# A change to a kernel

A Trainium2 kernel in raw Bass. Each change is traced through the code before it is run; then its result is given, and at the end why.

## The kernel

This version passes the check below. Parts that the changes do not touch are left out, as marked.

~~~python
from contextlib import ExitStack
import concourse.bass as bass
from concourse import mybir
F32 = mybir.dt.float32
F32R = mybir.dt.float32r
F16 = mybir.dt.float16
I32 = mybir.dt.int32
ALU = mybir.AluOpType
ACT = mybir.ActivationFunctionType
AX_X = mybir.AxisListType.X
P = 128
BATCH, SEQ, D = 32, 128, 256
VOCAB = 32000
CAT = 384
KC = CAT // P
HALVES = D // P
RES = 8
GROUPS = BATCH * SEQ // (P * RES)
GTOK = P * RES
BLK = 512
STATES = 16
HS = 512
HR = 256
# ... lines 24 to 26 left out
CH = 16
NQ = D // CH
TRIGHT, TLEFT = 4, 6
TRING = TRIGHT + TLEFT
# ... lines 31 to 45 left out
def tower(nc, ids, table, small, rows, w_a, w_b, w_e, kernel_rows, h_rows, out):
    ctx = ExitStack()
    with ctx:
        _tower(nc, ctx, ids, table, small, rows, w_a, w_b, w_e, kernel_rows, h_rows, out)
def _tower(nc, ctx, ids, table, small, rows, w_a, w_b, w_e, kernel_rows, h_rows, out):
    def sem(name):
        return ctx.enter_context(nc.semaphore(name))
    def sb(stack, name, shape, dt, side):
        return stack.enter_context(nc.sbuf_tensor(name, shape, dt, side=side))
    R, L = "right", "left"
    v_sb = sb(ctx, "v_sb", [P, HALVES, BATCH * SEQ], F32, R)
    w2_hi = sb(ctx, "w2_hi", [P, HALVES, D], F32R, R)
    w2_lo = sb(ctx, "w2_lo", [P, HALVES, D], F32R, R)
    bias_e = sb(ctx, "bias_e", [P, RES, D], F32, R)
    bias_row = sb(ctx, "bias_row", [P, 2, D], F32, R)
    w2_bias = bias_row[:, 0:1, :]
    vec = sb(ctx, "vec", [P, NSMALL], F32, R)
    ident = sb(ctx, "ident", [P, P], F32, R)
    stat = sb(ctx, "stat", [P, 4, 6], F32, R)
    mv = sb(ctx, "mv", [P, 4, 2], F32, R)
    rstd = sb(ctx, "rstd", [P, 4], F32, R)
    shift = sb(ctx, "shift", [P, 4], F32, R)
    minus_half = sb(ctx, "minus_half", [P, 1], F32, R)
    zero = sb(ctx, "zero", [P, 1], F32, R)
    warm_out = sb(ctx, "warm_out", [P, 2], F32, R)
    mid_bias = sb(ctx, "mid_bias", [P, HALVES], F32, R)
# ... lines 72 to 79 left out
    raw_w2 = flat[:, raw_at + (KC + 5) * D:raw_at + (KC + 7) * D]
    k_sum = flat[:, raw_at + (KC + 4) * D:raw_at + (KC + 5) * D].rearrange("p (h t) -> p h t", t=SEQ)
    mem_a = ExitStack()
    cat = sb(mem_a, "cat", [P, RES, CAT], F32, L)
    k_row = sb(mem_a, "k_row", [P, YLEN, 2, 2], F16, L)
    abar = sb(mem_a, "abar", [P, 7, HALVES * STATES], F32, L)
    catT_hi = sb(mem_a, "catT_hi", [P, 2, KC, P], F32R, L)
    catT_lo = sb(mem_a, "catT_lo", [P, 2, KC, P], F32R, L)
    proj_hi = sb(mem_a, "proj_hi", [P, KC, D], F32R, L)
    proj_lo = sb(mem_a, "proj_lo", [P, KC, D], F32R, L)
    hn = sb(mem_a, "hn", [P, 4, D], F32, L)
    h_ring = sb(mem_a, "h_ring", [P, 4, D], F32, L)
    hnT = sb(mem_a, "hnT", [P, 2, 2, HALVES, GTOK], F32R, L)
    hnT_hi, hnT_lo = hnT[:, :, 0, :, :], hnT[:, :, 1, :, :]
    x_pad = sb(mem_a, "x_pad", [P, 2, 4, SEQ + 2], F32, L)
    x_mid = sb(mem_a, "x_mid", [P, 2, 4, SEQ], F32, L)
    x_sil = sb(mem_a, "x_sil", [P, 4, 4, SEQ], F32, L)
    wv_hi = sb(mem_a, "wv_hi", [P, 2, HALVES, D], F32R, L)
    wv_lo = sb(mem_a, "wv_lo", [P, 2, HALVES, D], F32R, L)
    x_ids = sb(mem_a, "x_ids", [P, GROUPS, RES], I32, L)
    mask = sb(mem_a, "mask", [P, GROUPS, RES], F32, L)
    mem_a.close()
    mem_t = ExitStack()
    toep_l = sb(mem_t, "toep_l", [P, TLEFT, PAIRS, SEQ, 2, 2], F16, L)
    mem_t.close()
    zc_hi = sb(ctx, "zc_hi", [P, GROUPS, HALVES, P], F32R, L)
# ... lines 106 to 117 stand in the diff
    ssm_mem.close()
    h2_sb = sb(ctx, "h2_sb", [P, 2, GROUPS, D], F32, R)
    h2n = sb(ctx, "h2n", [P, 4, D], F32, R)
    h2nT_hi = sb(ctx, "h2nT_hi", [P, 2, HALVES, BLK], F32R, R)
    h2nT_lo = sb(ctx, "h2nT_lo", [P, 2, HALVES, BLK], F32R, R)
    hid_hi = sb(ctx, "hid_hi", [P, 4, BLK], F32R, R)
    hid_lo = sb(ctx, "hid_lo", [P, 4, BLK], F32R, R)
    act_out = sb(ctx, "act_out", [P, 4, BLK], F32, R)
    o_sb = sb(ctx, "o_sb", [P, 2, GROUPS, D], F32, R)
    ex_hi, ex_lo = [ex0_hi, ex1_hi], [ex0_lo, ex1_lo]
    ps = [ctx.enter_context(nc.psum_tensor(f"ps{i}", [P, BLK], F32)) for i in range(8)]
    CATP, EMBP, HNP, XP, MM = ps[0:2], ps[2:4], ps[4], ps[5], ps[6:8]
# ... lines 130 to 132 left out
    rows_in = sem("rows_in")
# ... lines 134 to 144 left out
    bias_scaled = sem("bias_scaled")
# ... lines 146 to 165 left out
    mm_done = sem("mm_done")
# ... lines 167 to 169 left out
    conv_done = sem("conv_done")
    sil_done = sem("sil_done")
    x_turned = sem("x_turned")
    x_hi_done = sem("x_hi_done")
    x_lo_done = sem("x_lo_done")
    toep_in = [sem(f"toep_in{s}") for s in range(TRING)]
    ssm_done = sem("ssm_done")
    y_low = sem("y_low")
# ... lines 178 to 184 stand in the diff
    ex_hi_done = sem("ex_hi_done")
    ex_done = sem("ex_done")
    h_back = [sem(f"h_back{s}") for s in range(2)]
    h_biased = sem("h_biased")
    zc_hi_done = sem("zc_hi_done")
    zc_lo_done = sem("zc_lo_done")
    w2_done = sem("w2_done")
    h2_done = sem("h2_done")
# ... lines 193 to 210 left out
    def f32(ap):
        return ap.bitcast(F32)
    def need(eng, signal, count, passed=None, value=1):
        if isinstance(count, int):
            if count > 0:
                eng.wait_ge(signal, count)
            return
        if passed is not None:
            eng.compute_val(count)
            eng.wait_ge(passed, value)
        eng.wait_ge(signal, count)
    def phase_a(i):
        def there(back):
            return 0 <= i - back < GROUPS if isinstance(i, int) else True
        out_ = []
        def add(name, back, index):
            if there(back):
                out_.append((name, i - back if back else i, index))
        def behind(name, r, lag, positions=range(RES)):
            at = (r - 3 - lag) % RES
            if at in positions:
                add(name, 1 if r >= 3 + lag else 2, positions.index(at))
        for r in range(RES):
            add("cat", 0, r)
            behind("out", r, 1)
            back, pair = (0, r - 3) if r >= 3 else (1, RES - 2)
            first_group = isinstance(i, int) and i == back
            def add_norm():
                if r % 2:
                    add("norm", back, pair)
                    add("norm", back, pair + 1)
            if not first_group:
                add_norm()
            add("emb", 0, r - 1) if r else add("emb", 1, RES - 1)
            add("stats", 0, r - 1) if r else add("stats", 1, RES - 1)
            add("aggr", 0, r - 1) if r else add("aggr", 1, RES - 1)
# ... lines 247 to 249 left out
            if r % 2 == 0:
                add("eps", 0, r - 2) if r else add("eps", 1, RES - 2)
            behind("conv_right", r, 1, X1_AT)
            if r in (0, 2):
                add("hn", 1, 2 + r // 2)
            if r in (4, 6):
                add("hn", 0, (r - 4) // 2)
            behind("x", r, 3, X1_AT)
            behind("silu", r, 2, X1_AT)
            add("mm", 2, 5 + r) if r < 3 else add("mm", 1, r - 3)
        return out_
    def need_hn(eng, i, r):
        if isinstance(i, int) and i <= 0:
# ... lines 263 to 278 left out
    BIAS_STEPS = 1 + 2 * RES
    def hn_bank():
        return HNP[:, :].rearrange("c (r h p) -> c h p r", r=2, h=HALVES)
    def hnT_at(t, i, pair):
        v = t[:, bass.ds(i & 1, 1), :, :].rearrange("c o h (p r) -> c (o h) p r", r=RES)
# ... lines 284 to 286 left out
    def x_at(t, i, u):
        k, half = u // 2, u % 2
        return t[:, half * P:(half + 1) * P, bass.ds(8 * i + 4 * k, 4)]
    def toep(q):
        slot = q % TRING
        return toep_r[:, slot, :, :, :, :] if slot < TRIGHT else toep_l[:, slot - TRIGHT, :, :, :, :]
    def y_part(q, bank, w):
        v = ps[2 * (q % 2) + bank][:, :].rearrange("t (c w b) -> t b w c", w=2, b=BATCH)
        return v[:, :, w, :]
    def y_at(q, bank):
        first = q * CH + bank * CH // 2
        return y_sb[:, :, first:first + CH // 2]
    def yt_bank(u):
        return ps[4 * (1 - u // 8) + u % 4]
    def tr2_bank(e, g):
# ... lines 302 to 322 stand in the diff
        sp.dma_start(x_ids[:, :, :], ids.rearrange("(g p r) -> p g r", p=P, r=RES)).then_inc(ids_in, 16)
        sp.dma_start(vec[:, :], small).then_inc(vec_in, 16)
        sp.dma_start(raw_a[:, 0:KC * D], w_a[:, 0:KC * D]).then_inc(wa_in, 16)
        def h_store(i, r):
            need(sp, h_done, RES * i + r + 1, ids_in, 16)
            sp.dma_start(h_rows[slot_of(r), :, bass.ds(i, 1), :].rearrange("p o c -> p (o c)"),
                         h_ring[:, r % 4, :]).then_inc(h_stored[r % 4], 16)
        def h_load(e, par):
            sp.dma_start(h_in[:, par, :, :],
                         h_rows[bass.ds(e, 1), :, :, :].rearrange("o p g c -> (o p) g c")).then_inc(h_back[par], 16)
        def toep_part(q, h, t):
            src = bass.AP(kernel_rows.tensor, q * PAIRS * 2 * YLEN + 2 * (h * HALF + t),
                          [[2, HALF], [2 * YLEN, PAIRS], [1, 2 * (SEQ - t)]])
            dst = toep(q)[h::2, :, t:, :, :].rearrange("p j t c w -> p j (t c w)").bitcast(F32)
            sp.dma_start(dst, src).then_inc(toep_in[q % TRING], 16)
        def toep_load(q):
            toep_part(q, 0, HALF if q >= TRING else 0)
            toep_part(q, 1, 0)
# ... lines 341 to 346 stand in the diff
                sp.dma_start(raw_a[:, KC * D:], w_a[:, KC * D:]).then_inc(wa_in, 16)
                piece_in(0)
        sp.dma_start(bias_row[:, 0:1, :], bass.AP(rows.tensor, D, [[0, P], [D, 1], [1, D]])).then_inc(rows_in, 16)
        sp.dma_start(bias_e[:, :, :], bass.AP(rows.tensor, 2 * D, [[0, P], [D, RES], [1, D]])).then_inc(rows_in, 16)
        for i in range(1, GROUPS - 1):
            for r in range(RES):
                h_store(i, r)
        last = GROUPS - 1
        h_store(last, 0)
        sp.wait_ge(k_out, 16)
        sp.wait_ge(wv_lo_done, 2)
# ... lines 358 to 362 left out
        sp.wait_ge(w_lo_done[1], 1)
        toep_load(3)
        h_store(last, 3)
        sp.wait_ge(cat_tr, RES * last + 6)
# ... lines 367 to 369 left out
        sp.wait_ge(emb_done, RES * last + 7)
        toep_load(5)
        h_store(last, 6)
        h_store(last, 7)
        toep_load(6)
        sp.wait_ge(hn_turned, 4 * GROUPS)
        for s in range(4):
            sp.wait_ge(h_stored[s], 16 * 2 * GROUPS)
        toep_load(7)
# ... lines 379 to 387 stand in the diff
            dst = out.rearrange("(g p r) c -> r p g c", p=P, r=RES)
            sp.dma_start(dst[bass.ds(r, 1), :, :, :].rearrange("o p g c -> (o p) g c"),
                         o_sb[:, par, :, :]).then_inc(stored[par], 16)
# ... lines 391 to 408 stand in the diff
        h_load(3, 1)
        with sp.Fori(0, 2) as i:
            store(2 * i + 1, 1)
            h_load(2 * i + 4, 0)
            store(2 * i + 2, 0)
            h_load(2 * i + 5, 1)
        store(RES - 3, 1)
        store(RES - 2, 0)
        dst = out.rearrange("(g p r) c -> r p g c", p=P, r=RES)[3 * (RES - 1) % RES]
        for g in range(GROUPS):
            sp.wait_ge(o_done, GROUPS * (RES - 1) + g + 1)
            sp.dma_start(dst[:, g, :], o_sb[:, 1, g, :]).then_inc(stored[1], 16)
        sp.wait_ge(stored[0], 16 * RES // 2)
        sp.wait_ge(stored[1], 16 * (RES // 2 - 1 + GROUPS))
    @block.gpsimd
    def _(pool):
# ... lines 425 to 429 left out
        def gather(i, r):
# ... lines 431 to 437 left out
            pool.indirect_dma_start(cat[:, r, :], None, table,
                                    bass.IndirectOffsetOnAxis(ap=x_ids[:, i, r:r + 1], axis=0),
                                    bounds_check=VOCAB - 1, oob_is_err=False).then_inc(gathered[r], 16)
        def power_pair(n, m):
            pool.wait_ge(eps_done, n // 2 + 1)
            nc.gpsimd.tensor_tensor(rstd[:, m:m + 2], rstd[:, m:m + 2], minus_half[:, :].broadcast_to([P, 2]),
# ... lines 444 to 452 left out
        def double(k, first, n_states):
            n = 1 << k
            at = slice(first, first + n_states)
            by = abar[:, k, at].rearrange("p (s o) -> p s o", o=1).broadcast_to([P, n_states, n])
            k_link(nc.gpsimd.tensor_tensor(power[:, at, n:2 * n], power[:, at, 0:n], by, ALU.mult))
        def fold(half, first, width, keep):
            at = half * STATES + first
            k_link(nc.gpsimd.tensor_tensor(power[:, at:at + width, :], power[:, at:at + width, :],
                                           power[:, at + keep:at + keep + width, :], ALU.add))
        def kernel_step(n):
# ... lines 463 to 478 left out
            elif n == 26:
                k_link(nc.gpsimd.tensor_tensor(k_sum[:, :, :], halves[:, :, 0, :], halves[:, :, 1, :], ALU.add))
            elif n == 27:
                k_link(nc.gpsimd.tensor_tensor(k_sum[:, :, 0], k_sum[:, :, 0], vec[:, C_D:C_D + 2], ALU.add))
# ... lines 483 to 485 left out
            else:
                k_link(nc.gpsimd.tensor_tensor(row_lo, k_sum[:, :, :], row_hi, ALU.subtract))
# ... lines 488 to 490 left out
        def piece_lo(n):
            src, hi, lo, _, _, _, _, _ = PIECES[n]
            pool.wait_ge(w_hi_done, n + 1)
            nc.gpsimd.tensor_tensor(lo, src, f32(hi), ALU.subtract).then_inc(w_lo_done[1], 1)
        def wv_part(m):
            pool.wait_ge(wa_hi, 2)
            nc.gpsimd.tensor_tensor(wv_lo[:, m, :, :].rearrange("p k n -> p (k n)"),
                                    raw_a[:, (KC + 2 * m) * D:(KC + 2 * m + 2) * D],
                                    f32(wv_hi[:, m, :, :].rearrange("p k n -> p (k n)")),
                                    ALU.subtract).then_inc(wv_lo_done, 1)
        def group(i):
            for r in range(RES):
                if i == GROUPS - 1 and r == 0:
                    piece_lo(0)
# ... lines 505 to 520 left out
        for r in range(1, LEAD):
            gather(0, r)
        for i in range(GROUPS):
            group(i)
        power_pair(RES * GROUPS - 2, (RES - 2) % 4)
        steps = 0
        def link(ins):
            nonlocal steps
# ... lines 529 to 542 stand in the diff
                           w_e[bass.ds(x, 1), :, :, :].rearrange("o p k n -> (o p) k n")).then_inc(ex_in[par], 16)
        def expert_split(n, par, times):
            to = 1 - par
            need(pool, ex_in[par], 16 * times - 16, half_set)
            nc.gpsimd.tensor_copy(ex_hi[to][:, :, :], stage[:, 2 * par:2 * par + 2, :]).then_inc(ex_hi_done, 1)
            need(pool, ex_hi_done, n - 1, half_set)
            nc.gpsimd.tensor_tensor(ex_lo[to][:, :, :], stage[:, 2 * par:2 * par + 2, :], f32(ex_hi[to][:, :, :]),
                                    ALU.subtract).then_inc(ex_done, 1)
            need(pool, ex_done, n - 1, half_set)
        def mixer_lo(e, g):
            need(pool, zc_hi_done, GROUPS * e + g + 1, half_set)
            nc.gpsimd.tensor_tensor(zc_lo[:, g, :, :], z_cols(e, g), f32(zc_hi[:, g, :, :]),
                                    ALU.subtract).then_inc(zc_lo_done, 1)
        def mixer_bias(e, par, g):
            need(pool, h2n_done, GROUPS * e + g + 1, half_set)
            at = h2_sb[:, par, g, :]
            nc.gpsimd.tensor_tensor(at, at, bias_e[:, bass.ds(e, 1), :].rearrange("p o c -> p (o c)"),
                                    ALU.add).then_inc(h2_biased, 1)
        def mixer_1():
# ... lines 562 to 568 stand in the diff
                    mixer_bias(0, 0, g + 2)
                    mixer_lo(1, g + 2)
            add_w2_bias(0, 2)
            for g in range(GROUPS):
                mixer_bias(1, 1, g)
        def mixer(e, par, times):
            mixer_lo(e, 0)
            mixer_lo(e, 1)
            for g in range(GROUPS):
                power_step(GROUPS * e + g, g, eps2_done, rstd2_done)
                if g == GROUPS - 1 and times is not None:
                    add_w2_bias(1 - par, times)
# ... lines 581 to 590 stand in the diff
            else:
                mixer(e + 1, 1 - par, times if bias else None)
            if load:
# ... lines 594 to 614 stand in the diff
            slot(2 * i + 1, 1, i + 2)
            slot(2 * i + 2, 0, i + 3)
        slot(5, 1, 4)
        slot(6, 0, 5, load=False, bias=False)
    @block.scalar
    def _(act):
        act.wait_ge(vec_in, 16)
        nc.scalar.activation(abar[:, 0, :], vec[:, C_A:C_A + 32], ACT.Sigmoid).then_inc(abar_done, 1)
# ... lines 623 to 626 left out
        def piece_hi(n):
            src, hi, _, signal, count, _, _, _ = PIECES[n]
            act.wait_ge(signal, count)
            nc.scalar.copy(hi, src).then_inc(w_hi_done, 1)
        def cat_hi(i, r):
# ... lines 632 to 634 left out
            if isinstance(i, int) and i == 1 and r >= 4:
                if r == 4:
                    act.wait_ge(rows_in, 32)
                    nc.scalar.mul(bias_row[:, 0, :], bias_row[:, 0, :], 0.5).then_inc(bias_scaled, 1)
                at = bias_e[:, 2 * r - 8:2 * r - 6, :]
                nc.scalar.mul(at, at, 0.25).then_inc(bias_scaled, 1)
                if r == RES - 1:
                    piece_hi(0)
        def h_out(i, r):
# ... lines 644 to 648 left out
            if isinstance(i, int) and n == 0:
                act.wait_ge(mask_step, 2)
            in_vocab = mask[:, bass.ds(i, 1), r:r + 1].rearrange("p o r -> p (o r)")
            nc.scalar.activation(h_ring[:, r % 4, :], EMBP[r % 2][:, 0:D], ACT.Identity, scale=in_vocab).then_inc(h_done, 1)
        def norm(i, r):
            if not isinstance(i, int) or i:
                return
            act.wait_ge(shift_done, r + 1)
            need(act, hn_turned, r // 2 - 1)
            nc.scalar.activation(hn[:, r % 4, :], h_ring[:, r % 4, :], ACT.Identity, bias=shift[:, r % 4:r % 4 + 1],
                                 scale=rstd[:, r % 4:r % 4 + 1]).then_inc(hn_first, 1)
            if r == 5:
                act.wait_ge(wa_in, 32)
                nc.scalar.copy(wv_hi[:, :, :, :].rearrange("p a k n -> p (a k n)"), raw_a[:, KC * D:]).then_inc(wa_hi, 1)
# ... lines 663 to 669 stand in the diff
            kind, g = PROJ[at]
            need(act, mm_done, 8 * i + at + 1)
            k, half = g // 2, g % 2
            if kind == X1:
                need(act, sil_done, 4 * i + g - 1)
                src = MM[at % 2][:, :].rearrange("p (b t) -> p b t", t=SEQ)
                nc.scalar.activation(x_mid[:, g % 2, :, :], src, ACT.Identity, bias=mid_bias[:, half:half + 1],
                                     scale=vec[:, C_CONV + 3 * half + 1:C_CONV + 3 * half + 2])
                nc.scalar.activation(x_pad[:, g % 2, :, 1:SEQ + 1], src, ACT.Identity,
                                     bias=vec[:, C_W1B + half:C_W1B + half + 1]).then_inc(mm_evac, 1)
            else:
                dst = v_sb[:, half, bass.ds(i * GTOK + k * BLK, BLK)]
                nc.scalar.activation(dst, MM[at % 2][:, :], ACT.Silu,
                                     bias=vec[:, C_V1B + half:C_V1B + half + 1]).then_inc(mm_evac, 1)
        def silu(i, g):
            need(act, conv_done, 4 * i + g + 1)
            by_half = x_sil[:, g, :, :].rearrange("c b (k h) -> c b h k", h=2)
            mid = x_mid[:, g % 2, :, :].rearrange("c b (h k) -> c b h k", h=2)
            nc.scalar.activation(by_half[:, :, ::-1, ::-1], mid, ACT.Silu).then_inc(sil_done, 1)
# ... lines 689 to 697 stand in the diff
                act.wait_ge(z_done, 8 + 2 * g + 2)
            need(act, w2_done, n - 3)
            nc.scalar.copy(zc_hi[:, g, :, :], z_cols(e, g)).then_inc(zc_hi_done, 1)
        def turn2_hi(e, par, g):
            need(act, tr2_done, GROUPS * e + g + 1)
            nc.scalar.copy(h2nT_hi[:, par, :, g * P:(g + 1) * P], tr2_bank(e, g)).then_inc(h2nT_hi_done, 1)
        def activate(e, n):
            kind, j, bank = PLAN[n]
            need(act, up_done, UNITS * e + n + 1)
            if kind == SHARED:
                nc.scalar.activation(act_out[:, n % 4, :], ps[bank][:, :], ACT.Silu,
                                     bias=vec[:, C_SB1 + j:C_SB1 + j + 1]).then_inc(act_done, 1)
            else:
                x = (e + (RES - 1)) & (RES - 1) if kind == OLD else e
                nc.scalar.activation(act_out[:, n % 4, :], ps[bank][:, :], ACT.Gelu,
                                     bias=vec[:, bass.ds(C_B1 + 2 * x + j, 1)]).then_inc(act_done, 1)
# ... lines 714 to 720 left out
        def slot(e, par, ahead, before):
            for n in range(UNITS):
                if ahead and 1 <= n <= 4:
                    zc(e + 1, n - 1)
                if n == 6:
                    nc.scalar.activation(warm_out[:, 1:2], zero[:, :], ACT.Gelu)
                activate(e, n)
                if n or before:
                    hidden_hi(*((e, n - 1) if n else (e - 1, UNITS - 1)))
# ... lines 730 to 744 stand in the diff
            slot(2 * i + 2, 0, True, True)
        slot(RES - 1, 1, False, True)
        hidden_hi(RES - 1, UNITS - 1)
    @block.vector
    def _(dve):
        for r in range(RES):
            nc.vector.memset(cat[:, r, :], 0.0).then_inc(cat_zero, 1)
        steps = 0
        def link(ins):
            nonlocal steps
            steps += 1
            ins.then_inc(k_step, 1)
            dve.wait_ge(k_step, steps)
# ... lines 758 to 767 left out
        link(nc.vector.tensor_tensor(power[:, :, 0], vec[:, C_B:C_B + 32], vec[:, C_C:C_C + 32], ALU.mult))
        dve.wait_ge(abar_done, 1)
        def square(k):
            link(nc.vector.tensor_tensor(abar[:, k + 1, :], abar[:, k, :], abar[:, k, :], ALU.mult))
        def double(k):
            n = 1 << k
            by = abar[:, k, :].rearrange("p (s o) -> p s o", o=1).broadcast_to([P, HALVES * STATES, n])
            link(nc.vector.tensor_tensor(power[:, :, n:2 * n], power[:, :, 0:n], by, ALU.mult))
            square(k)
        def last_square():
            square(5)
            assert steps == K_FIRST
# ... lines 780 to 782 left out
        nc.vector.tensor_tensor(proj_lo[:, :, :].rearrange("p k n -> p (k n)"), raw_a[:, 0:KC * D],
                                f32(proj_hi[:, :, :].rearrange("p k n -> p (k n)")), ALU.subtract).then_inc(wa_lo, 1)
        beside_cat = {0: lambda: double(2), 1: lambda: double(3), 2: lambda: double(4), 3: last_square}
        def cat_lo(i, r):
            need(dve, catT_hi_done, RES * i + r + 1)
            nc.vector.tensor_tensor(catT_lo[:, r % 2, :, :].rearrange("p k n -> p (k n)"), CATP[r % 2][:, 0:CAT],
                                    f32(catT_hi[:, r % 2, :, :].rearrange("p k n -> p (k n)")),
                                    ALU.subtract).then_inc(catT_lo_done, 1)
            if isinstance(i, int) and RES * i + r in beside_cat:
# ... lines 792 to 797 left out
        def add_eps(n, m, s_aggr, s_eps):
            need(dve, s_aggr, n + 1)
            nc.vector.tensor_scalar(rstd[:, m:m + 1], mv[:, m, 1:2], EPS, None, ALU.add).then_inc(s_eps, 1)
        def normalize(n, src, dst, m, s_rstd, s_out):
            need(dve, s_rstd, n + 1)
            nc.vector.tensor_scalar(dst, src, mv[:, m, 0:1], rstd[:, m:m + 1], ALU.subtract, ALU.mult).then_inc(s_out, 1)
# ... lines 804 to 809 left out
        def eps(i, r):
            m = r % 4
            need(dve, aggr_done, RES * i + r + 2)
            nc.vector.tensor_scalar(rstd[:, m:m + 2], mv[:, m:m + 2, 1], EPS, None, ALU.add).then_inc(eps_done, 1)
        def norm(i, r):
            n = RES * i + r
            m = r % 4
            if isinstance(i, int) and i == 0:
                dve.wait_ge(rstd_done, n + 1)
                nc.vector.scalar_tensor_tensor(shift[:, m:m + 1], mv[:, m, 0:1], -1.0, rstd[:, m:m + 1], ALU.mult,
                                               ALU.mult).then_inc(shift_done, 1)
            else:
                normalize(n, h_ring[:, m, :], hn[:, m, :], m, rstd_done, hn_done)
        def hn_lo(i, pair):
# ... lines 824 to 830 stand in the diff
            c = C_CONV + 3 * (g % 2)
            need(dve, mm_evac, 8 * i + X1_AT[g] + 1)
            nc.vector.scalar_tensor_tensor(x_mid[:, g % 2, :, :], x_pad[:, g % 2, :, 0:SEQ], vec[:, c:c + 1],
                                           x_mid[:, g % 2, :, :], ALU.mult, ALU.add).then_inc(conv_left, 1)
        def conv_after(i, g):
            c = C_CONV + 3 * (g % 2)
            need(dve, conv_left, 4 * i + g + 1)
            nc.vector.scalar_tensor_tensor(x_mid[:, g % 2, :, :], x_pad[:, g % 2, :, 2:SEQ + 2], vec[:, c + 2:c + 3],
                                           x_mid[:, g % 2, :, :], ALU.mult, ALU.add).then_inc(conv_done, 1)
        run_phase_a(dve, {"cat": cat_lo, "stats": stats, "norm": norm, "aggr": aggr, "conv_left": conv_before, "eps": eps,
                            "conv_right": conv_after, "hn": hn_lo, "x": x_lo_part})
        def piece_lo(n):
            src, hi, lo, _, _, _, _, _ = PIECES[n]
            dve.wait_ge(w_hi_done, n + 1)
            nc.vector.tensor_tensor(lo, src, f32(hi), ALU.subtract).then_inc(w_lo_done[0], 1)
        def z_part(u):
            half, k = u // 8, u % 8
            dve.wait_ge(yt_filled, u + 1)
            at = v_sb[:, half, k * BLK:(k + 1) * BLK]
            nc.vector.tensor_tensor(at, yt_bank(u)[:, :], at, ALU.mult).then_inc(z_done, 1)
        for q in range(NQ):
# ... lines 852 to 857 stand in the diff
        def mixer_out(e, par, g):
            n = GROUPS * e + g
            need(dve, w2_done, n + 1)
            need(dve, h_biased, e + 1)
            if g == 0:
                need(dve, o_done, GROUPS * (e - 1))
            at = h2_sb[:, par, g, :]
            nc.vector.tensor_tensor(at, w2_bank(e, g)[:, 0:D], h_in[:, par, g, :], ALU.add).then_inc(h2_done, 1)
            need(dve, h2_done, n + 1, pad_zero)
            bn_stats(at, g, stats2_done)
# ... lines 868 to 873 left out
        def turn2_lo(e, par, g):
            need(dve, h2nT_hi_done, GROUPS * e + g + 1)
            nc.vector.tensor_tensor(h2nT_lo[:, par, :, g * P:(g + 1) * P], tr2_bank(e, g),
                                    f32(h2nT_hi[:, par, :, g * P:(g + 1) * P]), ALU.subtract).then_inc(h2nT_lo_done, 1)
        def gate(e, n):
            kind, j, bank = PLAN[n]
            if kind == SHARED:
                need(dve, act_done, UNITS * e + n + 1)
                nc.vector.scalar_tensor_tensor(act_out[:, n % 4, :], ps[bank + 1][:, :], vec[:, C_SB3 + j:C_SB3 + j + 1],
                                               act_out[:, n % 4, :], ALU.add, ALU.mult).then_inc(gated, 1)
        def hidden_lo(e, n):
            kind, j, bank = PLAN[n]
            need(dve, hid_hi_done, UNITS * e + n + 1)
            nc.vector.scalar_tensor_tensor(hid_lo[:, n % 4, :], act_out[:, n % 4, :], 0.5 if kind == SHARED else 0.25,
                                           f32(hid_hi[:, n % 4, :]), ALU.mult, ALU.subtract).then_inc(hid_lo_done, 1)
        def finish(e, par, times):
            last_slot = isinstance(e, int) and e == RES - 1
# ... lines 891 to 895 left out
            need(dve, stored[par], times)
            for g in range(GROUPS):
                if last_slot and g == 2:
                    dve.wait_ge(l2_done, UNITS * RES)
                nc.vector.tensor_tensor(o_sb[:, par, g, :], ps[4 + g // 2][:, (g % 2) * D:(g % 2 + 1) * D],
                                        h2_sb[:, par, g, :], ALU.add).then_inc(o_done, 1)
        def slot(e, par, ahead, before, times=0):
            for n in range(UNITS):
                if n == 2 and before:
                    finish(e - 1, 1 - par, times)
                if ahead and 2 <= n <= 5:
                    mixer_out(e + 1, 1 - par, n - 2)
                    mixer_stats(e + 1, n - 2)
                gate(e, n)
                if n or before:
                    hidden_lo(*((e, n - 1) if n else (e - 1, UNITS - 1)))
                if ahead and 2 <= n <= 5:
                    mixer_norm(e + 1, 1 - par, n - 2)
                if ahead and 3 <= n <= 6:
# ... lines 915 to 922 stand in the diff
                mixer_norm(0, 0, g - 1)
            mixer_stats(0, g)
            if g >= 2:
# ... lines 926 to 936 stand in the diff
        with dve.Fori(0, 2) as i:
            slot(2 * i + 3, 1, True, True, 16 * i + 16)
            slot(2 * i + 4, 0, True, True, 16 * i + 16)
        slot(RES - 1, 1, False, True, 16 * 3)
        hidden_lo(RES - 1, UNITS - 1)
        finish(RES - 1, 1, 16 * 3)
    @block.tensor
    def _(pe):
# ... lines 945 to 955 left out
        def embed(i, r):
# ... lines 957 to 959 left out
            if isinstance(i, int) and n == 0:
# ... lines 961 to 965 left out
        def hn_turn(i, pair):
            need_hn(pe, i, 2 * pair + 1)
            need(pe, hnT_lo_done, 4 * i + pair)
            for r in range(2):
                for half in range(HALVES):
                    at = (r * HALVES + half) * P
                    last = nc.tensor.transpose(HNP[:, at:at + P], hn[:, (2 * pair + r) % 4, half * P:(half + 1) * P],
                                               ident[:, :])
            last.then_inc(hn_turned, 1)
        def x_turn(i, u, last_one=False):
            if isinstance(i, int) and i == GROUPS - 1 and u == 3 and not last_one:
# ... lines 977 to 981 left out
            last.then_inc(x_turned, 1)
        def project(i, at):
            which, g = PROJ[at]
            k, half = g // 2, g % 2
            need(pe, hnT_lo_done, 4 * i + 4)
            need(pe, mm_evac, 8 * i + at - 1)
            if isinstance(i, int) and i == 0 and at == 0:
                pe.wait_ge(wv_lo_done, 2)
            for kk in range(HALVES):
                x_parts = [t[:, bass.ds(i & 1, 1), kk, k * BLK:(k + 1) * BLK].rearrange("p o n -> p (o n)")
                           for t in (hnT_hi, hnT_lo)]
                last = three(MM[at % 2][:, :], wv_hi[:, which, kk, half * P:(half + 1) * P],
                             wv_lo[:, which, kk, half * P:(half + 1) * P], *x_parts, kk == 0, kk == HALVES - 1)
            last.then_inc(mm_done, 1)
# ... lines 996 to 1007 left out
        for q in range(NQ):
            loads = q // TRING
            pe.wait_ge(toep_in[q % TRING], 32 * (1 + loads))
            for j in range(CH):
# ... lines 1012 to 1015 left out
                at = ps[2 * (q % 2) + bank][:, k * 2 * BATCH:(k + 1) * 2 * BATCH]
                t_hi, t_lo = toep(q)[:, j // 2, :, j % 2, 0], toep(q)[:, j // 2, :, j % 2, 1]
                nc.tensor.matmul(at, t_hi, x_sb[:, c, :, :].rearrange("u w b -> u (w b)"), start=True, stop=False,
                                 skip_group_check=True)
                last = nc.tensor.matmul(at[:, 0:BATCH], t_lo, x_hi[:, c, :], start=False, stop=True,
                                        skip_group_check=True)
                if k == CH // 2 - 1:
                    last.then_inc(ssm_done, 1)
            if q == 0:
                x_turn(GROUPS - 1, 3, last_one=True)
            if q == NQ // 2 - 1:
                pe.wait_ge(x_lo_done, 16)
            if q >= NQ // 2:
                if q == NQ // 2:
                    pe.wait_ge(y_done, NQ)
                y_turn(q - NQ // 2)
# ... lines 1032 to 1040 stand in the diff
                             w2_hi[:, k, :], w2_lo[:, k, :], k == 0, k == HALVES - 1)
            last.then_inc(w2_done, 1)
        def mixer_turn(e, g):
            n = GROUPS * e + g
            need(pe, h2n_done, n + 1)
            if isinstance(e, int) and e == 0:
                need(pe, h2nT_lo_done, g - 1)
                need(pe, h2_done, 2)
# ... lines 1049 to 1061 left out
        def hidden(e, par, n):
# ... lines 1063 to 1066 left out
            for which in range(2 if kind == SHARED else 1):
                for k in range(HALVES):
                    if kind == SHARED:
                        w_hi = sw_hi[:, 2 * which + k, j * P:(j + 1) * P]
                        w_lo = sw_lo[:, 2 * which + k, j * P:(j + 1) * P]
                    else:
                        m = par if kind == NEW else 1 - par
                        at = slice(k * HR + j * P, k * HR + (j + 1) * P)
                        w_hi, w_lo = ex_hi[m][:, 0, at], ex_lo[m][:, 0, at]
                    last = three(ps[bank + which][:, :], w_hi, w_lo, h2nT_hi[:, par, k, :], h2nT_lo[:, par, k, :],
                                 k == 0, k == HALVES - 1)
            last.then_inc(up_done, 1)
        def second(e, par, n):
            kind, j, bank = PLAN[n]
            need(pe, hid_lo_done, UNITS * e + n + 1)
            if n == 0:
                need(pe, o_done, GROUPS * e)
# ... lines 1084 to 1090 stand in the diff
            else:
                m = par if kind == NEW else 1 - par
                w_hi, w_lo = ex_hi[m][:, 1, j * D:(j + 1) * D], ex_lo[m][:, 1, j * D:(j + 1) * D]
            for g in range(GROUPS):
                last = three(ps[4 + g // 2][:, (g % 2) * D:(g % 2 + 1) * D], hid_hi[:, n % 4, g * P:(g + 1) * P],
                             hid_lo[:, n % 4, g * P:(g + 1) * P], w_hi, w_lo, n == 0 and g % 2 == 0, n == UNITS - 1,
                             shared_bank=True)
                if isinstance(e, int) and e == RES - 1 and n == UNITS - 1 and g == 1:
                    last.then_inc(l2_half_done, 1)
# ... lines 1100 to 1109 stand in the diff
                if n >= 2:
                    second(e, par, n - 2)
                elif before:
                    second(e - 1, 1 - par, UNITS - 2 + n)
                if ahead and 1 <= n <= 4:
                    mixer_mm(e + 1, n - 1)
        pe.wait_ge(y_done, 2 * NQ)
# ... lines 1117 to 1129 left out
def kernel(**inputs):
# ... lines 1131 to 1145 left out
    row = col = 0
    for t in range(4):
        e, p = a[f"L0_tok_emb{t}"], a[f"L0_tok_proj{t}"]
        table[row:row + e.shape[0], col:col + e.shape[1]] = e
        proj[col:col + e.shape[1]] = p.T
        row, col = row + e.shape[0], col + e.shape[1]
# ... lines 1152 to 1155 left out
    rows = np.concatenate([a["L0_attn_w2_b"], a["L0_ffn_sb2"], a["L0_ffn_b2"].reshape(-1)])
    w_a = np.concatenate([tiles(proj), tiles(a["L0_attn_w1_w"].T), tiles(a["L0_attn_v1_w"].T)], axis=1)
    w_b = np.concatenate([tiles(a["L0_attn_w2_w"].T), tiles(a["L0_ffn_sw1"]), tiles(a["L0_ffn_sw3"]),
                          tiles(a["L0_ffn_sw2"])], axis=1).reshape(P, 7, BLK)
    w_e = np.stack([np.stack([tiles(a["L0_ffn_w1"][e]), tiles(a["L0_ffn_w2"][e])], axis=1) for e in range(RES)])
    arrays = {"ids": a["x"].reshape(-1), "table": table, "small": small, "rows": rows, "w_a": w_a, "w_b": w_b, "w_e": w_e}
# ... lines 1162 to 1171 left out
~~~

## The check

Each version is built for the chip and then run in the instruction-level simulator with its race detector on. The run must end, and the outputs must be finite and agree with the reference within bounds. A version can fail by a data race, a semaphore race, a deadlock, NaN or inf, wrong values, a read of memory that it has not written, or a refusal by the build. The simulator fills memory that was never written with NaN and refuses most reads of bytes that still belong to an earlier tile.

## Change 1, to the kernel above

~~~diff
--- before.py
+++ after.py
@@ -106,12 +106,13 @@
     zc_lo = sb(ctx, "zc_lo", [P, GROUPS, HALVES, P], F32R, L)
     ex0_hi = sb(ctx, "ex0_hi", [P, 2, BLK], F32R, L)
     ex0_lo = sb(ctx, "ex0_lo", [P, 2, BLK], F32R, L)
-    h_in = sb(ctx, "h_in", [P, 2, GROUPS, D], F32, L)
+    ex1_hi = sb(ctx, "ex1_hi", [P, 2, BLK], F32R, L)
+    ex1_lo = sb(ctx, "ex1_lo", [P, 2, BLK], F32R, L)
     sw_hi = sb(ctx, "sw_hi", [P, 6, BLK], F32R, L)
     sw_lo = sb(ctx, "sw_lo", [P, 6, BLK], F32R, L)
-    ex1_hi = sb(ctx, "ex1_hi", [P, 2, BLK], F32R, L)
-    ex1_lo = sb(ctx, "ex1_lo", [P, 2, BLK], F32R, L)
+    h_in = sb(ctx, "h_in", [P, 2, GROUPS, D], F32, L)
     stage = sb(ctx, "stage", [P, 4, BLK], F32, L)
+    first_row = stage[:, 1:2, 0:D]
     mem_y = ExitStack()
     y_sb = sb(mem_y, "y_sb", [P, BATCH, D], F32, L)
     mem_y.close()
@@ -178,7 +179,7 @@
     y_done = sem("y_done")
     yt_filled = sem("yt_filled")
     z_done = sem("z_done")
-    piece_sem = [sem(f"piece_in{n}") for n in range(9)]
+    piece_sem = [sem(f"piece_in{n}") for n in range(10)]
     w_hi_done = sem("w_hi_done")
     w_lo_done = [sem("w_lo_dve"), sem("w_lo_pool")]
     ex_in = [sem(f"ex_in{s}") for s in range(2)]
@@ -302,21 +303,22 @@
         bank = ps[5 if isinstance(e, int) and e == 0 and g % 2 else 7]
         return bank[:, 0:D].rearrange("c (h p) -> c h p", h=HALVES)
     def w2_bank(e, g):
-        return ps[(4, 5, 6, 4)[g] if isinstance(e, int) and e == 0 else 6]
+        return ps[(4, 5, 6, 3)[g] if isinstance(e, int) and e == 0 else 6]
     def z_cols(e, g):
         r = (3 * e) & (RES - 1)
         v = v_sb[:, :, g * GTOK:(g + 1) * GTOK].rearrange("c h (p r) -> c h r p", r=RES)
         return v[:, :, bass.ds(r, 1), :].rearrange("c h o p -> c h (o p)")
     free = o_sb[:, :, :, :].rearrange("p a g c -> p (a g c)")
-    raws = [raw_w2, stage[:, 2:4, :], stage[:, 0, :], stage[:, 1, :]] + [free[:, n * BLK:(n + 1) * BLK] for n in range(4)]
+    raws = [raw_w2] + [stage[:, n, :] for n in (2, 3, 0, 1)] + [free[:, n * BLK:(n + 1) * BLK] for n in range(4)]
     raws += [stage[:, 2:4, :]]
-    his = [w2_hi[:, :, :].rearrange("p k n -> p (k n)"), ex1_hi[:, :, :]] + [sw_hi[:, n, :] for n in range(6)]
-    los = [w2_lo[:, :, :].rearrange("p k n -> p (k n)"), ex1_lo[:, :, :]] + [sw_lo[:, n, :] for n in range(6)]
-    his, los = his + [ex0_hi[:, :, :]], los + [ex0_lo[:, :, :]]
-    sources = [w_b[:, 0, :], w_e[RES - 1]] + [w_b[:, n, :] for n in range(1, 7)] + [w_e[0]]
-    LO_BY = (1, 1, 0, 0, 0, 0, 0, 0, 1)
+    his = [w2_hi[:, :, :].rearrange("p k n -> p (k n)"), ex1_hi[:, 0, :], ex1_hi[:, 1, :]]
+    los = [w2_lo[:, :, :].rearrange("p k n -> p (k n)"), ex1_lo[:, 0, :], ex1_lo[:, 1, :]]
+    his += [sw_hi[:, n, :] for n in range(6)] + [ex0_hi[:, :, :]]
+    los += [sw_lo[:, n, :] for n in range(6)] + [ex0_lo[:, :, :]]
+    sources = [w_b[:, 0, :], w_e[RES - 1][:, 0, :], w_e[RES - 1][:, 1, :]] + [w_b[:, n, :] for n in range(1, 7)] + [w_e[0]]
+    LO_BY = (1, 1, 1, 1, 1, 0, 0, 0, 0, 1)
     PIECES = [(raws[n], his[n], los[n], piece_sem[n], 16, LO_BY[n], LO_BY[:n + 1].count(LO_BY[n]), sources[n])
-              for n in range(9)]
+              for n in range(10)]
     block = ctx.enter_context(nc.Block())
     @block.sync
     def _(sp):
@@ -341,6 +343,8 @@
         def piece_in(n):
             raw, _, _, signal, _, _, _, src = PIECES[n]
             sp.dma_start(raw, src).then_inc(signal, 16)
+        def w2_row_in(to):
+            sp.dma_start(to, bass.AP(rows.tensor, 0, [[0, P], [D, 1], [1, D]])).then_inc(rows_in, 16)
         for r in range(RES):
             h_store(0, r)
             if r == 0:
@@ -379,9 +383,19 @@
         sp.wait_ge(mm_done, 8 * last)
         toep_load(8)
         toep_load(9)
+        sp.wait_ge(mm_done, 8 * GROUPS)
+        w2_row_in(first_row)
+        h_load(0, 0)
+        piece_in(1)
+        piece_in(2)
+        h_load(1, 1)
+        piece_in(3)
         for q in range(TRING, NQ):
             sp.wait_ge(ssm_done, 2 * (q - TRING + 1))
             toep_load(q)
+            if q == TRING + 1:
+                sp.wait_ge(h_biased, 2)
+                piece_in(4)
         def store(e, par):
             need(sp, o_done, GROUPS * e + GROUPS, ids_in, 16)
             r = (3 * e) & (RES - 1)
@@ -391,18 +405,12 @@
         def piece_used(n):
             sp.wait_ge(w_lo_done[PIECES[n][5]], PIECES[n][6])
         sp.wait_ge(bias_step, BIAS_STEPS)
-        sp.dma_start(w2_bias, bass.AP(rows.tensor, 0, [[0, P], [D, 1], [1, D]])).then_inc(rows_in, 16)
-        sp.wait_ge(ssm_done, 2 * (TRING - 3))
-        h_load(0, 0)
-        piece_in(1)
-        piece_in(2)
-        piece_in(3)
-        h_load(1, 1)
-        sp.wait_ge(ssm_done, 2 * NQ)
-        for n in range(4, 8):
+        w2_row_in(w2_bias)
+        sp.wait_ge(ssm_done, 2 * (NQ - 2))
+        for n in range(5, 9):
             piece_in(n)
         sp.wait_ge(w_lo_done[1], 3)
-        piece_in(8)
+        piece_in(9)
         sp.wait_ge(h2_done, GROUPS)
         h_load(2, 0)
         store(0, 0)
@@ -529,14 +537,14 @@
             steps += 1
             ins.then_inc(bias_step, 1)
             pool.wait_ge(bias_step, steps)
-        pool.wait_ge(bias_scaled, 5)
-        pool.wait_ge(ssm_done, 1)
-        link(nc.gpsimd.tensor_copy(bias_row[:, 1, :], bias_e[:, RES - 1, :]))
-        for e in range(RES - 1, -1, -1):
-            before = bias_e[:, e - 1, :] if e else bias_row[:, 1, :]
-            link(nc.gpsimd.tensor_tensor(bias_e[:, e, :], bias_e[:, e, :], before, ALU.add))
-            link(nc.gpsimd.tensor_tensor(bias_e[:, e, :], bias_e[:, e, :], bias_row[:, 0, :], ALU.add))
-        assert steps == BIAS_STEPS
+        def bias_steps():
+            pool.wait_ge(bias_scaled, 5)
+            link(nc.gpsimd.tensor_copy(bias_row[:, 1, :], bias_e[:, RES - 1, :]))
+            for e in range(RES - 1, -1, -1):
+                before = bias_e[:, e - 1, :] if e else bias_row[:, 1, :]
+                link(nc.gpsimd.tensor_tensor(bias_e[:, e, :], bias_e[:, e, :], before, ALU.add))
+                link(nc.gpsimd.tensor_tensor(bias_e[:, e, :], bias_e[:, e, :], bias_row[:, 0, :], ALU.add))
+            assert steps == BIAS_STEPS
         def expert_in(n, par):
             x = (n + (RES - 1)) & (RES - 1)
             pool.dma_start(stage[:, 2 * par:2 * par + 2, :],
@@ -562,7 +570,7 @@
             for g in range(2):
                 mixer_lo(1, g)
                 mixer_bias(0, 0, g)
-            piece_lo(8)
+            piece_lo(9)
             for g in range(GROUPS):
                 power_step(GROUPS + g, g, eps2_done, rstd2_done)
                 if g < 2:
@@ -581,10 +589,10 @@
                 mixer_bias(e, par, g)
                 if g + 2 < GROUPS:
                     mixer_lo(e, g + 2)
-        def add_w2_bias(par, times):
+        def add_w2_bias(par, times, row=w2_bias):
             need(pool, h_back[par], 16 * times, half_set)
             at = h_in[:, par, :, :]
-            nc.gpsimd.tensor_tensor(at, at, w2_bias[:, :, :].broadcast_to([P, GROUPS, D]), ALU.add).then_inc(h_biased, 1)
+            nc.gpsimd.tensor_tensor(at, at, row.broadcast_to([P, GROUPS, D]), ALU.add).then_inc(h_biased, 1)
         def slot(e, par, times, load=True, bias=True):
             if isinstance(e, int) and e == 0:
                 mixer_1()
@@ -594,21 +602,18 @@
                 expert_in(e + 3, 1 - par)
             need(pool, l2_done, UNITS * e + 2, half_set)
             expert_split(e + 2, par, times)
-        def first_expert_lo(layer):
-            if layer == 0:
-                pool.wait_ge(w_hi_done, 2)
-            nc.gpsimd.tensor_tensor(ex1_lo[:, layer, :], stage[:, 2 + layer, :], f32(ex1_hi[:, layer, :]),
-                                    ALU.subtract).then_inc(w_lo_done[1], 1)
         pool.wait_ge(rows_in, 48)
-        add_w2_bias(0, 1)
-        first_expert_lo(0)
+        add_w2_bias(0, 1, first_row)
+        add_w2_bias(1, 1, first_row)
+        bias_steps()
+        for n in range(1, 5):
+            piece_lo(n)
         for g in range(GROUPS):
             mixer_lo(0, g)
-        first_expert_lo(1)
         for g in range(GROUPS):
             power_step(g, g, eps2_done, rstd2_done)
-        add_w2_bias(1, 1)
-        pool.wait_ge(w_lo_done[0], LO_BY.count(0))
+        pool.wait_ge(rows_in, 64)
+        pool.wait_ge(w_lo_done[1], 5)
         expert_in(2, 0)
         slot(0, 0, 2)
         with pool.Fori(0, 2) as i:
@@ -663,7 +668,9 @@
         def hn_hi(i, pair):
             need(act, hn_turned, 4 * i + pair + 1)
             nc.scalar.copy(hnT_at(hnT_hi, i, pair), hn_bank()).then_inc(hnT_hi_done, 1)
-        def x_hi_part(i, u):
+        def x_hi_part(i, u, last_one=False):
+            if isinstance(i, int) and i == GROUPS - 1 and u == 3 and not last_one:
+                return
             need(act, x_turned, 4 * i + u + 1)
             nc.scalar.copy(x_at(x_hi, i, u), x_bank()).then_inc(x_hi_done, 1)
         def out_(i, at):
@@ -689,9 +696,15 @@
         act.wait_ge(pad_zero, 1)
         run_phase_a(act, {"cat": cat_hi, "emb": h_out, "norm": norm, "hn": hn_hi, "x": x_hi_part, "out": out_, "silu": silu})
         for q in range(NQ):
+            if q == 0:
+                act.wait_ge(x_turned, 4 * GROUPS)
             for bank in range(2):
                 act.wait_ge(ssm_done, 2 * q + bank + 1)
                 nc.scalar.copy(y_at(q, bank), y_part(q, bank, 1)).then_inc(y_low, 1)
+            if q == 1:
+                x_hi_part(GROUPS - 1, 3, last_one=True)
+            if q in (8, 9, 10, 11):
+                piece_hi(q - 7)
         def zc(e, g):
             n = GROUPS * e + g
             if isinstance(e, int) and e == 0:
@@ -730,15 +743,16 @@
                 if ahead and 3 <= n <= 6:
                     turn2_hi(e + 1, 1 - par, n - 3)
         piece_hi(1)
+        piece_hi(5)
+        piece_hi(6)
         for g in range(GROUPS):
             zc(0, g)
             if g < 2:
-                piece_hi(2 + g)
+                piece_hi(7 + g)
         nc.scalar.activation(warm_out[:, 1:2], zero[:, :], ACT.Gelu)
         for g in range(GROUPS):
             turn2_hi(0, 0, g)
-            piece_hi(4 + g)
-        piece_hi(8)
+        piece_hi(9)
         slot(0, 0, True, False)
         with act.Fori(0, 3) as i:
             slot(2 * i + 1, 1, True, True)
@@ -824,7 +838,9 @@
             need(dve, hnT_hi_done, 4 * i + pair + 1)
             nc.vector.tensor_tensor(hnT_at(hnT_lo, i, pair), hn_bank(), f32(hnT_at(hnT_hi, i, pair)),
                                     ALU.subtract).then_inc(hnT_lo_done, 1)
-        def x_lo_part(i, u):
+        def x_lo_part(i, u, last_one=False):
+            if isinstance(i, int) and i == GROUPS - 1 and u == 3 and not last_one:
+                return
             need(dve, x_hi_done, 4 * i + u + 1)
             nc.vector.tensor_tensor(x_at(x_lo, i, u), x_bank(), x_at(x_hi, i, u), ALU.subtract).then_inc(x_lo_done, 1)
         def conv_before(i, g):
@@ -852,6 +868,8 @@
             for bank in range(2):
                 dve.wait_ge(y_low, 2 * q + bank + 1)
                 nc.vector.tensor_tensor(y_at(q, bank), y_part(q, bank, 0), y_at(q, bank), ALU.add).then_inc(y_done, 1)
+            if q == 1:
+                x_lo_part(GROUPS - 1, 3, last_one=True)
             if q > NQ // 2:
                 z_part(q - NQ // 2 - 1)
         z_part(NQ // 2 - 1)
@@ -915,8 +933,6 @@
                     turn2_lo(e + 1, 1 - par, n - 3)
         for u in range(8, 16):
             z_part(u)
-        piece_lo(2)
-        piece_lo(3)
         for g in range(GROUPS):
             mixer_out(0, 0, g)
             if g >= 1:
@@ -926,11 +942,9 @@
                 turn2_lo(0, 0, g - 2)
         mixer_norm(0, 0, 3)
         turn2_lo(0, 0, 2)
-        piece_lo(4)
         turn2_lo(0, 0, 3)
-        piece_lo(5)
-        piece_lo(6)
-        piece_lo(7)
+        for n in range(5, 9):
+            piece_lo(n)
         slot(0, 0, True, False)
         slot(1, 1, True, True)
         slot(2, 0, True, True)
@@ -1032,9 +1046,7 @@
         def mixer_mm(e, g):
             n = GROUPS * e + g
             need(pe, zc_lo_done, n + 1)
-            if isinstance(e, int) and e == 0:
-                need(pe, h2_done, g - 2)
-            else:
+            if not isinstance(e, int) or e:
                 need(pe, h2_done, n)
             for k in range(HALVES):
                 last = three(w2_bank(e, g)[:, 0:D], zc_hi[:, g, k, :], zc_lo[:, g, k, :],
@@ -1084,7 +1096,7 @@
             if n == 0 and isinstance(e, int) and e == 0:
                 pe.wait_ge(w_lo_done[1], 3)
             if n == 2 and isinstance(e, int) and e == 0:
-                pe.wait_ge(w_lo_done[0], LO_BY.count(0))
+                pe.wait_ge(w_lo_done[0], 4)
             if kind == SHARED:
                 at = slice(j % 2 * D, (j % 2 + 1) * D)
                 w_hi, w_lo = sw_hi[:, 4 + j // 2, at], sw_lo[:, 4 + j // 2, at]
@@ -1100,10 +1112,10 @@
             last.then_inc(l2_done, 1)
         def slot(e, par, ahead, before):
             need(pe, h2nT_lo_done, GROUPS * e + GROUPS)
-            first_use = {0: (1, 2), 2: (0, 4), 6: (1, 4)} if isinstance(e, int) and e == 0 else {}
+            first_use = {0: ((1, 2),), 2: ((1, 5), (0, 2)), 6: ((1, 6),)} if isinstance(e, int) and e == 0 else {}
             for n in range(UNITS):
-                if n in first_use:
-                    pe.wait_ge(w_lo_done[first_use[n][0]], first_use[n][1])
+                for by, count in first_use.get(n, ()):
+                    pe.wait_ge(w_lo_done[by], count)
                 hidden(e, par, n)
                 if ahead and 3 <= n <= 6:
                     mixer_turn(e + 1, n - 3)
~~~

### Trace

1. Hunks in order.
- Left layout: `ex1_hi`/`ex1_lo` move before `sw_hi`, `h_in` after `sw_lo`. `first_row` names part of `stage`.
- `piece_sem` grows from 9 to 10.
- `w2_bank(0, 3)`: `ps[4]` becomes `ps[3]`. The raws, his, los, sources and `LO_BY` tables are renumbered to ten pieces.
- SP: `w2_row_in`, early `h_load` and `piece_in(1..4)`, then pieces 5..8 after `ssm_done` 28, then piece 9.
- Pool: `bias_steps` becomes a function, `piece_lo(9)`, `row=` argument, pieces 1..4 by `piece_lo`, new waits `rows_in` 64 and `w_lo_done[1]` 5.
- ACT: last x part deferred, `x_turned` wait, `piece_hi(q - 7)` in the loop, new calls after it.
- DVE: last x part deferred, `piece_lo(5..8)` after the first mixer.
- PE: `h_2done` wait dropped for e = 0 in `mixer_mm`; new counts in `second` and `slot`.

2. Left layout in bytes from the common base. `zc_hi` 0–4096, `zc_lo` to 8192, `ex0` to 16384, `ex1` to 24576, `sw_hi` to 36864, `sw_lo` to 49152, `h_in` to 57344, `stage` to 65536, then `y_sb`. `toep_l` takes 6 × 8 × 128 × 4 × 2 = 49152, with 8192 a slot. `h_in` and `stage` therefore start just past it. In `mem_a` those bytes belong to `hnT`, roughly 35.7K to 68.5K; `YLEN` is not printed, and 256 is assumed. Its last readers are the projections, and `sp.wait_ge(mm_done, 8 * GROUPS)` stands before the first new load.

3. Could early writes to `ex1` and `sw` hit live `toep_l` slots? `ex1` is slot 2 (q = 6), `sw_hi` slots 3 and 4 (q = 7, 8), and `sw_lo` ends in slot 5 (q = 9). ACT writes `ex1_hi[:, 0]` at q = 8 after `ssm_done` 18, and `sw_hi[:, 0]` at q = 10 after 22. Slots 0 and 1, reused by q = 14 and 15, hold only `zc` and `ex0`, which come later. No conflict.

4. `rows_in`: `bias_row` 16, `bias_e` 32, `first_row` 48, `w2_bias` 64. The fourth DMA follows `bias_step`, which follows Pool's wait for 48. ACT's wait for 32 lies in group 1, before `mm_done` 32 can exist. `piece_in(4)` overwrites `stage[:, 1]` only after `h_biased` 2, when both adds have read `first_row`. The later `add_w2_bias(0, 2)` reads `w2_bias` after `pool.wait_ge(rows_in, 64)`. Counts agree.

5. Deferred x part. PE runs q = 0, then `x_turn(..., last_one=True)`. ACT waits `x_turned` 16 before touching `y_sb`, which lies over `x_sil`; PE's q = 0 does not need ACT's copy first, so no cycle shows. ACT and DVE do part 15 after q = 1, and PE asks `x_lo_done` 16 after q = 7, before channels 128 and up. Lines 977 to 981 and 1012 to 1015 are left out.

6. `ssm_done` 28 before writing `free` in `o_sb`. q = 10..13 use the right slots 0..3, while 14 and 15 use left slots, so `toep_r` is free. Whether `o_sb` lies over `toep_r` or over `x_sb` is set by lines 72 to 79, which are left out.

7. `ps[3]` for `mixer_mm(0, 3)`: `zc(0, 3)` waits `z_done` 8 + 6 + 2 = 16, so every `yt_bank` read is over, and `zc_lo_done` 4 carries this to PE. Banks 4, 5, 6 and 3 are distinct, so the dropped wait has nothing left to guard.

8. Now `w_hi_done`, an ACT count that `piece_lo(n)` reads as n + 1. ACT issues `piece_hi(0)` in phase A; then `if q in (8, 9, 10, 11): piece_hi(q - 7)` gives 1, 2, 3, 4, for a count of 5. After the loop stand `piece_hi(1)`, `piece_hi(5)` and `piece_hi(6)`. The first is an unchanged context line, so piece 1 is copied a second time and the count becomes 6 without piece 5. Does that second copy do harm?

9. The second copy reads `stage[:, 2, :]` and rewrites `ex1_hi[:, 0, :]`. Its only explicit wait is `act.wait_ge(signal, count)` on `piece_sem[1]` at 16, long since met; ACT's preceding waits reach `ssm_done` 32.

10. Other users of those bytes. Pool's `piece_lo(1)` waits `w_hi_done` 2, met by the first copy, and reads `ex1_hi[:, 0, :]`, then counts `w_lo_done[1]`. ACT never waits on that semaphore before rewriting. Indirect paths: `ssm_done` 32 needs PE, PE needs SP's `toep_load`, and SP's loop waits only `h_biased` 2 from Pool, which precedes `piece_lo(1)`. The rewrite is not ordered after Pool's read.

11. The source bytes are worse. SP, after `ssm_done` 28 and `w_lo_done[1]` 3 (pieces 0, 1, 2), issues `piece_in(9)` into `stage[:, 2:4, :]`. Neither wait covers ACT's second read of `stage[:, 2, :]`, which comes after `ssm_done` 32. The DMA write and the ACT read run unordered. If the DMA lands first, `ex1_hi[:, 0]` receives expert 0's data beside the old `ex1_lo`, giving wrong values. PE's `hidden(0, 0, 0)` is fenced only by `w_lo_done[1]` 2 and the mixer chain.

12. Does the shifted count open more? `piece_lo(5)` needs 6, met by the duplicate, but DVE has by then waited `h2nT_hi_done` 4, which follows pieces 5..8 in ACT's FIFO. `piece_lo(9)` needs 10, which piece 8 meets; Pool has first waited `zc_hi_done` 6 in `mixer_lo(1, 1)`, issued on ACT after `piece_hi(9)`. The Trainium skill states ScalarE's queue is strict FIFO, so these close.

13. PE counts: `w_lo_done[1]` 2, 3, 5 and 6 are pieces 1, 2, 4 and 9; `w_lo_done[0]` 2 and 4 are pieces 6 and 8. `expert_in(2, 0)` follows `w_lo_done[1]` 5, so `stage[:, 0:2]` is free. Consistent.

14. Weighing: the leftover `piece_hi(1)` makes two pairs with no order, ACT's write of `ex1_hi[:, 0]` against Pool's read, and ACT's read of `stage[:, 2]` against the DMA of piece 9. These are missing orders on every schedule, while wrong values depend on the DMA landing early. The forecast is a data race, with wrong values as second choice.

Verdict before the run: it fails with a data race (chance of passing: 5 in 100).

### Result

The version failed with a data race.

~~~text
RaceCondition: Single-core race (core 0)
WRITE(ex1_hi) without proper synchronization with prior op READ(ex1_hi) which is Pool instruction #113, but this WRITE is only synchronized with Pool instructions through #95.
Prior Instruction I-548 :  PL TensorTensor wait:S[w_hi_done]>=2 out=[dt.float32r@ex1_lo_set:[[1024, 128], [1, 512]]] in=[dt.float32@stage_set+1024:[[2048, 128], [1, 512]], dt.float32@ex1_hi_set:[[1024, 128], [1, 512]]] op=AluOpType.subtract  update:S[w_lo_pool]++1
Current Instruction I-1510 : ACT TensorCopy wait:S[piece_in1]>=16 out=[dt.float32r@ex1_hi_set:[[1024, 128], [1, 512]]] in=[dt.float32@stage_set+1024:[[2048, 128], [1, 512]]]  update:S[w_hi_done]++1
~~~

## Trying a fix

Steps 8 to 10 found it: I-1510 is the leftover `piece_hi(1)` after ACT's loop, rewriting `ex1_hi[:, 0, :]`. I-548, Pool #113, is `piece_lo(1)`; ACT knows Pool only through #95. Removing that call also ends step 11's pair and restores the `w_hi_done` numbering.

~~~diff
--- before.py
+++ after.py
@@ -743,5 +743,4 @@
                 if ahead and 3 <= n <= 6:
                     turn2_hi(e + 1, 1 - par, n - 3)
-        piece_hi(1)
         piece_hi(5)
         piece_hi(6)
~~~

ACT now issues pieces 0 to 9 once each in order, so `w_hi_done` n + 1 means piece n and reaches 10. Every wait on it remains reachable. `piece_in(9)` follows Pool's pieces 1 and 2, which follow ACT's only reads of `stage[:, 2:4, :]`. The remaining risk is a hidden second fault, chiefly `o_sb` written at `ssm_done` 28, since its neighbours in the right-hand layout lie in left-out lines. Chance of passing: 86 in 100.

The patched version passed the check.

The pass confirms that nothing else fails in the check; the patched version was not run on a chip. The patch cures the fault: the second write is gone, no wait is added and nothing of the change is given up. "ACT's only reads of `stage[:, 2:4, :]`" is false: `piece_hi(9)` reads those bytes again, after `piece_in(9)`. The `o_sb` remark admits that it rests on left-out lines.

## Why change 1 failed

In the earlier passing kernel the call after the loop was the only copy of piece 1, and `first_expert_lo` read `ex1_hi` behind it.

On a chip the reported pair alone would likely be harmless, since intact `stage` bytes give identical values. The code also leaves the second copy's read of `stage[:, 2, :]` unordered with `piece_in(9)`; if that DMA lands first, `ex1_hi` takes expert 0's data (not run). The deciding rule, no order between engines without synchronization, is what the message applies; the Trainium skill's overview likewise calls unsynced access a real hazard.

The trace in hindsight. Steps 8 to 10 decided it. Step 1's `h_2done` is `h2_done` in the code. The counts in steps 12 and 13 recount correctly: with the duplicate, piece 8 brings `w_hi_done` to 10.

Step 2 assumed `YLEN`; steps 5 and 6 rested partly on left-out lines. The pass of the patched version settles those doubts for the simulator. The second pair, in step 11, is not in the message; the patched version lacks it, because ACT's one read of piece 1 in `stage[:, 2, :]` precedes `piece_lo(1)`, and SP waits for `w_lo_done[1]` 3 before `piece_in(9)`.

To carry over. When a call that fills a buffer and counts a semaphore is moved into a loop, expand the loop's indices and check that the old call is gone. A second copy rewrites bytes whose readers the first count already released, and shifts every later count by one.
